# A change to a kernel

A Trainium2 kernel in raw Bass. Each change is traced through the code before it is run; then its result is given, and at the end why.

## The inputs

From the reference program:

~~~python
kernel_name = 'mk_macaron_d1_jaxref_r4_4d12ae'
~~~

The reference program's inputs, by name, type and shape:

~~~text
L0_attn_x: float32 [8, 1024, 256]
L0_attn_maa_x: float32 [256]
L0_attn_maa_w: float32 [256]
L0_attn_maa_k: float32 [256]
L0_attn_maa_v: float32 [256]
L0_attn_maa_r: float32 [256]
L0_attn_maa_g: float32 [256]
L0_attn_maa_w1: float32 [256, 160]
L0_attn_maa_w2: float32 [5, 32, 256]
L0_attn_Wr: float32 [256, 256]
L0_attn_Wk: float32 [256, 256]
L0_attn_Wv: float32 [256, 256]
L0_attn_Wo: float32 [256, 256]
L0_attn_gate_w1: float32 [256, 64]
L0_attn_gate_w2: float32 [64, 256]
L0_attn_time_decay: float32 [256]
L0_attn_decay_w1: float32 [256, 64]
L0_attn_decay_w2: float32 [64, 256]
L0_attn_u: float32 [4, 64]
L0_attn_ln_g: float32 [256]
L0_attn_ln_b: float32 [256]
L0_ffn_router_w: float32 [16, 256]
L0_ffn_router_b: float32 [16]
L0_ffn_w1: float32 [16, 256, 1024]
L0_ffn_b1: float32 [16, 1024]
L0_ffn_w2: float32 [16, 1024, 256]
L0_ffn_b2: float32 [16, 256]
~~~

## The kernel

This version passes the check below. Parts that the changes do not touch are left out, as marked.

~~~python
import concourse.bass as bass
from concourse import mybir
from contextlib import ExitStack
F32 = mybir.dt.float32
F32R = mybir.dt.float32r
U32 = mybir.dt.uint32
ALU = mybir.AluOpType
ACT = mybir.ActivationFunctionType
AX = mybir.AxisListType
P = 128
T = 8192
SEQ = 1024
D = 256
DC = D // P
E = 16
TOPK = 2
CAP = 1280
DFF = 1024
FC = DFF // P
NT = T // P
GQ = 4
NG = NT // GQ
GT = GQ * P
BS = 256
NB = CAP // BS
H = 4
N = 64
LEVELS = 7
SKIP = 1 << 20
def due(value):
    return not isinstance(value, int) or value > 0
def loop(eng, count, step):
    step(0)
    with eng.Fori(1, count) as i:
        step(i)
def loop_with_last(eng, count, step):
    step(0, False)
    with eng.Fori(1, count - 1) as i:
        step(i, False)
    step(count - 1, True)
class Chain:
    def __init__(self, eng, sem, base=0):
        self.eng, self.sem, self.base, self.n = eng, sem, base, 0
    def __call__(self, ins):
        ins.then_inc(self.sem, 1)
        self.n += 1
    def settle(self):
        self.eng.wait_ge(self.sem, self.base + self.n)
def constants(nc, S):
    done, made, zeroed = S.sem("const_loaded"), S.sem("const_made"), S.sem("const_zeroed")
    with nc.Block() as block:
        @block.sync
        def _(sp):
            n = 0
            for dst, src in S.loads:
                sp.dma_start(dst, src).then_inc(done, 16)
                n += 16
            sp.wait_ge(done, n)
            sp.wait_ge(zeroed, 1)
        @block.vector
        def _(dve):
            dve.memset(S.zeros[:, :], 0.0).then_inc(zeroed, 1)
        @block.gpsimd
        def _(pool):
            c = Chain(pool, made)
            c(pool.memset(S.ones[:, :], 1.0))
            c(pool.memset(S.eps[:, 0:1], 1e-5))
            c(pool.memset(S.gidx[:, NT:, :], 0))
            c(pool.memset(S.eps[:, 1:2], 0.00064))
            c(pool.memset(S.ident[:, :], 0.0))
            c(pool.memset(S.before[:, :], 1.0))
            c(pool.iota(S.iota_i[:, :], pattern=[[1, E]], base=0, channel_multiplier=0))
            c.settle()
            c(pool.tensor_copy(S.iota_f[:, :], S.iota_i[:, :]))
            c(pool.affine_select(out=S.ident[:, :], in_=S.ident[:, :], compare_op=ALU.not_equal, fill=1.0,
                                 base=0, pattern=[[-1, P]], channel_multiplier=1))
            c(pool.affine_select(out=S.before[:, :], in_=S.before[:, :], compare_op=ALU.is_gt, fill=0.0,
                                 base=0, pattern=[[1, P]], channel_multiplier=-1))
            c.settle()
def level_masks(nc, S):
    made = S.sem("masks_made")
    with ExitStack() as ctx, nc.Block() as block:
# ... lines 83 to 88 left out
        def _(pool):
            pool.iota(s_i[:, :], pattern=[[0, N]], base=0, channel_multiplier=1).then_inc(iot, 1)
            pool.iota(t_i[:, :], pattern=[[1, N]], base=0, channel_multiplier=0).then_inc(iot, 1)
        @block.vector
        def _(dve):
# ... lines 94 to 111 left out
def layer_norm(dve, c, S, st, mv, rstd, rstd_at, x_tiles, out_tiles, ready):
    for q in range(GQ):
        c(dve.bn_stats(st[:, q, :], x_tiles(q)))
    c.settle()
    S.apart(dve)
    for q in range(GQ):
        c(dve.bn_aggr(mv[:, q, :], st[:, q, :]))
    c.settle()
    dve.sem_inc(S.var_ready, 1)
    dve.wait_ge(S.rstd_ready, rstd_at)
    c(dve.reciprocal(rstd, rstd))
    c.settle()
    for q in range(GQ):
        ins = dve.tensor_scalar(out_tiles(q), x_tiles(q), mv[:, q, 0:1], rstd[:, q:q + 1],
                                ALU.subtract, ALU.mult)
        if q < GQ - 1:
            c(ins)
    ins.then_inc(ready, 1)
def root(act, S, var, eps, out, at):
# ... lines 131 to 137 stand in the diff
        def ps(name, shape):
# ... lines 139 to 171 stand in the diff
        logits_ready = sem("logits_ready")
        counts_ready = sem("counts_ready")
        seen_ready = sem("seen_ready")
        prefix_ready = sem("prefix_ready")
# ... lines 176 to 368 stand in the diff
            return ctx.enter_context(nc.sbuf_tensor(f"{tag}e_{name}", shape, dt))
        def ps(name, shape):
            return ctx.enter_context(nc.psum_tensor(f"{tag}e_{name}", shape, F32))
        def sem(name):
            return S.sem(f"{tag}_{name}")
        HI, LO = 0, 1
        XR = 2
        M = 2 * NB
        HB = FC // 2
        WP = 4
        stage = [sb(f"stage{k}", [P, DFF]) for k in range(2)]
        w1 = [[sb(f"w1_{u}{k}", [P, DC, DFF], F32R) for k in "hl"] for u in range(2)]
        w2 = [[sb(f"w2_{u}{k}", [P, FC, D], F32R) for k in "hl"] for u in range(2)]
        b2 = [sb(f"b2_{u}", [P, D]) for u in range(2)]
        xp = [sb(f"xp{b}", [P, 2, D]) for b in range(XR)]
        xT = [[sb(f"xT{r}{k}", [P, DC, BS], F32R) for k in "hl"] for r in range(2)]
# ... lines 385 to 387 left out
        pT = [ps(f"pT{r}", [P, DC, BS]) for r in range(2)]
# ... lines 389 to 397 left out
        xT_ready = [sem(f"exT_ready{r}") for r in range(2)]
# ... lines 399 to 418 left out
        with nc.Block() as block:
            @block.sync
            def _(sp):
                def weights(i, u, k):
                    if due(part(i, u, k)):
                        sp.wait_ge(w_split[k % 2], part(i, u, k))
# ... lines 425 to 430 left out
                    sp.dma_start(dst, src).then_inc(w_loaded[k % 2], 16)
                for k in range(WP):
                    weights(0, 0, k)
                def step(i, last):
                    for m in range(M):
                        u, b = m // NB, m % NB
                        if due(half(i, m)):
                            sp.wait_ge(xp_used[m % XR], half(i, m))
                        sp.dma_start(xp[m % XR][:, :, :], xp_d[i * M + m]).then_inc(xp_loaded[m % XR], 16)
                        if b == 0:
                            o = m + NB - 1
                            if due(half(i, o) + 1 - M // 2):
                                sp.wait_ge(out_ready[o % 2], half(i, o) + 1 - M // 2)
                            sp.dma_start(b2[u][:, :], S.b2[i * 2 + u].partition_broadcast(P)).then_inc(b2_loaded[u], 16)
                        if b < WP and not (last and u == 1):
                            weights(i, u + 1, b)
                loop_with_last(sp, E // 2, step)
            @block.tensor
            def _(pe):
                def turn(i, m):
                    pe.wait_ge(xp_loaded[m % XR], half(i, m) * 16 + 16)
                    if due(half(i, m)):
                        pe.wait_ge(xT_ready[m % 2], half(i, m))
                    for q in range(2):
                        for k in range(DC):
                            t = pe.transpose(pT[m % 2][:, k, q * P:(q + 1) * P], xp[m % XR][:, q, k * P:(k + 1) * P],
                                             S.ident[:, :])
                    t.then_inc(xp_used[m % XR], 1)
                passes = [(HI, HI), (HI, LO), (LO, HI)]
                def up(i, m):
                    u = m // NB
                    pe.wait_ge(xT_ready[m % 2], half(i, m) + 1)
# ... lines 463 to 491 left out
                def step(i):
                    turn(i, 0)
                    for m in range(M):
                        up(i, m)
                        if m + 1 < M:
                            turn(i, m + 1)
                        if m:
                            down(i, m - 1)
                    down(i, M - 1)
                loop(pe, E // 2, step)
            @block.scalar
            def _(act):
                def step(i):
# ... lines 505 to 507 left out
                    for m in range(M):
                        if due(half(i, m)):
                            act.wait_ge(down_done[m % 2], half(i, m))
                        for f in range(FC):
# ... lines 512 to 516 left out
                            for dst in (h32, hT[m % 2][HI]):
                                t = act.activation(dst[:, f, :], pH[:, f, :], ACT.Gelu,
                                                   bias=S.b1[:, bass.ds(i * (2 * FC) + ((m // NB) * FC + f), 1)])
# ... lines 520 to 525 left out
                for r in range(2):
                    act.wait_ge(stored[r], E // 2 * (M // 2) * 16)
            @block.gpsimd
            def _(pool):
# ... lines 530 to 535 left out
                def step(i, last):
                    for m in range(M):
                        if m % NB < WP and not (last and m >= NB):
                            before = m - m % NB - 1
                            if due(half(i, before) + 1):
                                pool.wait_ge(down_done[before % 2], half(i, before) + 1)
                            weights_high(i, m // NB + 1, m % NB)
                loop_with_last(pool, E // 2, step)
            @block.vector
            def _(dve):
                def weights_low(i, u, k):
                    dve.wait_ge(w_high[k % 2], part(i, u, k) + 1)
                    dve.tensor_tensor(whole(u, k, LO), stage[k % 2][:, :], whole(u, k, HI),
                                      ALU.subtract).then_inc(w_split[k % 2], 1)
                def turned(i, m):
# ... lines 551 to 553 left out
                    dve.tensor_copy(xT[m % 2][HI][:, :, :], pT[m % 2][:, :, :]).then_inc(xT_high[m % 2], 1)
                    dve.wait_ge(xT_high[m % 2], half(i, m) + 1)
                    dve.tensor_tensor(xT[m % 2][LO][:, :, :], pT[m % 2][:, :, :], xT[m % 2][HI][:, :, :],
                                      ALU.subtract).then_inc(xT_ready[m % 2], 1)
                def out(i, m):
# ... lines 559 to 563 left out
                    dve.tensor_tensor(ob[m % 2][:, :, :], pO[m % 2][:, :, :],
                                      b2[m // NB][:, :].unsqueeze(1).to_broadcast([P, 2, D]),
                                      ALU.add).then_inc(out_ready[m % 2], 1)
                for k in range(WP):
                    weights_low(0, 0, k)
                def step(i, last):
                    turned(i, 0)
                    for m in range(M):
                        if due(half(i, m)):
                            dve.wait_ge(down_done[m % 2], half(i, m))
                        for h in range(HB):
                            dve.wait_ge(gelu_done[h], i * M + (m + 1))
                            dve.tensor_tensor(hidden(hT[m % 2][LO], h), hidden(h32, h), hidden(hT[m % 2][HI], h),
                                              ALU.subtract).then_inc(h_split[h], 1)
# ... lines 578 to 585 left out
def combine(nc, S, tag):
    with ExitStack() as ctx:
        CB = 4
        rows = [ctx.enter_context(nc.sbuf_tensor(f"{tag}c_rows{u}", [P, GQ, TOPK, D], F32)) for u in range(CB)]
# ... lines 590 to 596 left out
        with nc.Block() as block:
            @block.vector
            def _(dve):
                def prepare(i, u):
                    dve.tensor_copy(idx[u][:, :, :],
                                    S.gidx[:, bass.ds((i * CB + u) * GQ, GQ), :]).then_inc(idx_ready, 1)
                def step(i, last):
                    for u in range(CB):
                        dve.wait_ge(gathered[u], i * (16 * GQ * TOPK) + 16 * GQ * TOPK)
# ... lines 606 to 620 left out
            def _(pool):
                def step(i):
                    for u in range(CB):
                        pool.wait_ge(idx_ready, i * CB + u + 1)
                        if not isinstance(i, int):
                            pool.wait_ge(added, (i - 1) * (CB * GQ) + (u + 1) * GQ)
                        S.apart(pool)
                        for q in range(GQ):
                            for k in range(TOPK):
                                pool.indirect_dma_start(
                                    rows[u][:, q, k, :], None, S.eout[:, :],
                                    bass.IndirectOffsetOnAxis(ap=idx[u][:, q, k:k + 1], axis=0)
                                ).then_inc(gathered[u], 16)
                loop(pool, NG // CB, step)
            @block.sync
            def _(sp):
                def step(g):
                    sp.wait_ge(added, g * GQ + GQ)
                    sp.dma_start(o_grp[g], S.x_sb[:, bass.ds(g * GQ, GQ), :]).then_inc(out_stored, 16)
                loop(sp, NG, step)
                sp.wait_ge(out_stored, NG * 16)
def mix(nc, S):
    NJ = 36
    NBK = 4
    with ExitStack() as ctx:
        def sb(name, shape, dt=F32):
            return ctx.enter_context(nc.sbuf_tensor(f"m_{name}", shape, dt))
        def sem(name):
            return S.sem(f"m_{name}")
        st = sb("st", [P, GQ, 6])
        mv = sb("mv", [P, GQ, 2])
        rstd = sb("rstd", [P, GQ])
        xT = sb("xT", [P, DC, GT + 1])
# ... lines 654 to 666 left out
        G = sb("G", [P, GQ, D])
# ... lines 668 to 673 left out
        xn = Y2
# ... lines 675 to 682 left out
        S.lev = sb("lev", [P, 6, N], mybir.dt.int32)
        S.diag = sb("diag", [P, N])
# ... lines 685 to 693 left out
        S.ch = sb("ch", [P, 8, DC])
        S.maa_w1 = sb("maa_w1", [P, DC, 160])
        S.maa_w2 = sb("maa_w2", [P, D])
        S.maa_w2g = sb("maa_w2g", [32, D])
        S.Wr, S.Wk, S.Wv, S.Wo = (sb(n, [P, DC, D]) for n in ("Wr", "Wk", "Wv", "Wo"))
        S.gw1 = sb("gw1", [P, DC, N])
        S.gw2 = sb("gw2", [N, D])
        S.dw1 = sb("dw1", [P, DC, N])
        S.dw2 = sb("dw2", [N, D])
        S.ln_g = sb("ln_g", [P, D])
        S.ln_b = sb("ln_b", [P, D])
# ... lines 705 to 710 left out
        xn_ready = sem("xn_ready")
        carry_ready = sem("carry_ready")
        turned = sem("turned")
        xT_ready = sem("xT_ready")
# ... lines 715 to 745 left out
        def before(g, j, last=False):
# ... lines 747 to 751 left out
        def fill(pe, g, j, last=False):
            if due(before(g, j, last)):
                pe.wait_ge(drained[j % NBK], before(g, j, last))
            return B[j % NBK]
# ... lines 756 to 767 left out
        with nc.Block() as block:
            @block.sync
            def _(sp):
                for dst, src in loads:
                    sp.dma_start(dst, src).then_inc(weights_loaded, 16)
            @block.vector
            def _(dve):
# ... lines 775 to 813 left out
                def shift(G):
# ... lines 815 to 879 left out
                def state(g):
                    c = Chain(dve, state_chain, g * (4 * GQ))
                    for q in range(GQ):
# ... lines 883 to 885 left out
                        for r in range(2):
                            for h in range(2):
                                rows = slice(h * N, h * N + N)
# ... lines 889 to 911 left out
                def normalise(g, last):
                    c = Chain(dve, norm_chain, g * NORM + 3)
                    dve.wait_ge(S.rstd_ready, gn_roots(g, last))
                    c(dve.reciprocal(rvar[:, :], rvar[:, :]))
                    c.settle()
                    dve.wait_ge(yc_ready, g + 1)
                    c(dve.tensor_tensor(yh(Y), yh(Y), bc(rvar), ALU.mult))
                    c.settle()
                    dve.tensor_tensor(Y[:, :, :], Y[:, :, :], S.ln_g[:, :].unsqueeze(1).to_broadcast([P, GQ, D]),
                                      ALU.mult).then_inc(yn_ready, 1)
# ... lines 922 to 959 left out
            def _(pool):
# ... lines 961 to 987 left out
                def step(i, last):
                    for u in range(2):
                        g = i * 2 + u
                        end = last and u == 1
                        if not end:
                            for j in range(6):
                                mix_in(g + 1, j)
                        gate(g)
                        if not end:
                            for j in range(6, 10):
                                mix_in(g + 1, j)
                            gather(g + 2, u)
# ... lines 1000 to 1002 left out
            def _(act):
# ... lines 1004 to 1014 left out
                def projections(g):
# ... lines 1016 to 1026 left out
                    for k in range(DC):
                        act.wait_ge(wl_ready, g * 2 + (k + 1))
                        act.activation(rate[k], tot[1][:, :] if k == 0 else xxx[:, 0, :], ACT.Exp).then_inc(achain, 1)
                    act.wait_ge(achain, g * 2 + 2)
                    for k in range(DC):
                        act.activation(W[:, k * GT:(k + 1) * GT], rate[k], ACT.Exp, scale=-1.0).then_inc(w_ready, 1)
                    for j, t in ((V0, V), (G0, G)):
                        for k in range(2):
                            b = full(act, g, j + k)
                            act.copy(t[:, 2 * k:2 * k + 2, :],
                                     b[:, :].rearrange("p (q d) -> p q d", d=D)).then_inc(drained[(j + k) % NBK], 1)
                            emptied(act, g, j + k)
                            act.sem_inc(v_ready if t is V else g_ready, 1)
                def assemble(g):
# ... lines 1041 to 1046 left out
                    act.copy(Af[0:N, :, 0:N], A[0:N, :, :]).then_inc(af_ready, 1)
                    act.copy(Af[N:P, :, N:P], A[N:P, :, :]).then_inc(af_ready, 1)
# ... lines 1049 to 1052 left out
                def outputs(g):
                    for q in range(GQ):
                        b = full(act, g, Y0 + 2 * q)
                        act.copy(Y[:, q, :], b[:, 0:D]).then_inc(drained[(Y0 + 2 * q) % NBK], 1)
                        emptied(act, g, Y0 + 2 * q)
                        act.sem_inc(y_ready, 1)
# ... lines 1059 to 1062 left out
                def gated(g):
                    act.wait_ge(yg_turned, g + 1)
                    act.copy(ygT[:, :, :], PA[:, :, :]).then_inc(ygT_ready, 1)
# ... lines 1066 to 1088 left out
            def _(pe):
                pairs = [(r, h) for r in range(2) for h in range(2)]
                def halves(r, ks, rp):
                    for q in range(GQ):
                        for c in range(2):
                            ts = slice(q * P + c * N, q * P + c * N + N)
                            for h in range(2):
                                rows = slice(h * N, h * N + N)
# ... lines 1097 to 1100 left out
                def turn_in(G):
                    pe.wait_ge(xn_ready, G + 1)
# ... lines 1103 to 1165 left out
                def levels(g):
# ... lines 1167 to 1171 left out
                    for l in range(7):
                        for r in range(2):
# ... lines 1174 to 1180 left out
                            for q in range(GQ):
                                for h in range(2):
                                    rows = slice(h * N, h * N + N)
# ... lines 1184 to 1250 left out
class Shared:
    def __init__(self, nc, ctx):
        self.nc, self.ctx, self.stage_sems = nc, ctx, []
    def sem(self, name):
        s = self.nc.alloc_semaphore(name=name)
        self.stage_sems.append(s)
        return s
    def keep(self):
        self.stage_sems = []
    def end_stage(self):
        self.nc.clear_and_free_semaphores(self.stage_sems)
        self.nc.all_engine_barrier()
        self.stage_sems = []
    def apart(self, eng):
        eng.sem_inc(self.passed, 1)
    def check(self, n, want, what):
        assert n == want, (what, n, want)
def program(nc, x, rwT, rb, w1, b1T, w2, b2, chvec, maa_w1, maa_w2, Wr, Wk, Wv, Wo, gw1, gw2, dw1, dw2,
            ln_g, ln_b, out):
    with ExitStack() as ctx:
        S = Shared(nc, ctx)
        def sb(name, shape, dt=F32):
            return ctx.enter_context(nc.sbuf_tensor(name, shape, dt))
# ... lines 1274 to 1280 stand in the diff
        S.eout = nc.dram_tensor("eout", [E * CAP, D], F32, kind="Internal").ap()
        S.keep()
        S.x_sb = sb("x_sb", [P, NT, D])
        S.gidx = sb("gidx", [P, NT + GQ, TOPK], U32)
        S.gw = sb("gw", [P, NT, TOPK])
        S.b1 = sb("b1", [P, E * FC])
        S.b2 = b2
        S.rb = sb("rb", [P, E])
        S.rwT = sb("rwT", [P, DC, E])
        S.eps = sb("eps", [P, 2])
        S.ident = sb("ident", [P, P])
        S.before = sb("before", [P, P])
        S.ones = sb("ones", [P, P])
        S.iota_i = sb("iota_i", [P, E], mybir.dt.int32)
        S.iota_f = sb("iota_f", [P, E])
        rows = lambda w: w.rearrange("(c p) n -> p c n", p=P)
# ... lines 1297 to 1303 stand in the diff
            for tag in "ab":
                route(nc, S, tag)
                S.end_stage()
                experts(nc, S, tag)
                S.end_stage()
                if tag == "a":
                    mix(nc, S)
                    S.end_stage()
            combine(nc, S, tag)
def kernel(**inputs):
    import numpy as np
    import concourse.bacc as bacc
    from concourse.bass_utils import run_bass_kernel_spmd
    f = lambda k: np.asarray(inputs[k])
    att = lambda k: f("L0_attn_" + k)
    ffn = lambda k: f("L0_ffn_" + k)
    vectors = [att("maa_x"), att("maa_w"), att("maa_k"), att("maa_v"), att("maa_r"), att("maa_g"),
               att("time_decay"), att("u").reshape(-1)]
    arrays = {
        "x": att("x").reshape(T, D),
        "rwT": ffn("router_w").T,
        "rb": ffn("router_b"),
        "w1": ffn("w1"),
        "b1T": ffn("b1").reshape(E, FC, P).transpose(2, 0, 1).reshape(P, E * FC),
# ... lines 1328 to 1344 left out
~~~

## The check

Each version is built for the chip and then run in the instruction-level simulator with its race detector on. The run must end, and the outputs must be finite and agree with the reference within bounds. A version can fail by a data race, a semaphore race, a deadlock, NaN or inf, wrong values, a read of memory that it has not written, or a refusal by the build. The simulator fills memory that was never written with NaN and refuses most reads of bytes that still belong to an earlier tile. The race detector takes semaphore waits and drains, with what follows from them, as order. Queue order serves between TensorE's matmuls and transposes, except in the row-tile case below; on another engine it does not order a compute instruction's write after an earlier compute instruction's read, whatever the distance. It also counts as data races, when nothing orders them, two engines on one PSUM bank and 32-partition quadrant, reads included; two matmuls from different row tiles of one tiling mode into one bank and quadrant; and two Pool instructions in which different Q7 cores both read or both write the same 16 partitions, the cores being counted from each operand's start partition. A wait on an engine's compute instruction covers its earlier compute instructions. Most reads of SBUF or PSUM bytes last written under another tensor's name are refused, padding included.

## Change 1, to the kernel above

~~~diff
--- before.py
+++ after.py
@@ -131,7 +131,6 @@
     act.wait_ge(S.var_ready, at)
     act.activation(out, var, ACT.Sqrt, bias=eps).then_inc(S.rstd_ready, 1)
 def route(nc, S, tag):
-    PER = 76
     with ExitStack() as ctx:
         def sb(name, shape, dt=F32):
             return ctx.enter_context(nc.sbuf_tensor(f"{tag}r_{name}", shape, dt))
@@ -139,33 +138,38 @@
             return ctx.enter_context(nc.psum_tensor(f"{tag}r_{name}", shape, F32))
         def sem(name):
             return S.sem(f"{tag}_{name}")
-        xn = [sb(f"xn{u}", [P, GQ, D]) for u in range(4)]
+        RING = 4
+        xn = [sb(f"xn{u}", [P, GQ, D]) for u in range(RING)]
+        sidx = [sb(f"sidx{u}", [P, GQ, TOPK], U32) for u in range(RING)]
         xT = [sb(f"xT{u}", [P, DC, GT]) for u in range(2)]
-        st = sb("st", [P, 2, GQ, 6])
-        mv = sb("mv", [P, 2, GQ, 2])
-        rstd = sb("rstd", [P, 2, GQ])
+        st = [sb(f"st{u}", [P, GQ, 6]) for u in range(2)]
+        mv = [sb(f"mv{u}", [P, GQ, 2]) for u in range(2)]
+        rstd = [sb(f"rstd{u}", [P, GQ]) for u in range(2)]
+        shift = [sb(f"shift{u}", [P, GQ]) for u in range(2)]
         logit = [sb(f"logit{u}", [P, GQ, E]) for u in range(2)]
         top = [sb(f"top{u}", [P, GQ, 8]) for u in range(2)]
         topi = [sb(f"topi{u}", [P, GQ, 8], U32) for u in range(2)]
         ef = [sb(f"ef{u}", [P, GQ, TOPK]) for u in range(2)]
         oh = [sb(f"oh{u}", [P, GQ * TOPK, E]) for u in range(2)]
         cnt = [sb(f"cnt{u}", [P, GQ, E]) for u in range(2)]
-        sumc = sb("sumc", [P, E])
+        sumc = [sb(f"sumc{u}", [P, E]) for u in range(2)]
         seen = [sb(f"seen{u}", [P, E]) for u in range(2)]
-        pex = [sb(f"pex{u}", [P, GQ * TOPK, E]) for u in range(2)]
-        pos = [sb(f"pos{u}", [P, GQ, TOPK]) for u in range(2)]
-        slot = [sb(f"slot{u}", [P, GQ, TOPK]) for u in range(2)]
-        kept = [sb(f"kept{u}", [P, GQ, TOPK]) for u in range(2)]
-        over = [sb(f"over{u}", [P, GQ, TOPK]) for u in range(2)]
-        sidx = [sb(f"sidx{u}", [P, GQ, TOPK], U32) for u in range(4)]
+        pex = sb("pex", [P, GQ * TOPK, E])
+        pos = sb("pos", [P, GQ, TOPK])
+        slot = sb("slot", [P, GQ, TOPK])
+        kept = sb("kept", [P, GQ, TOPK])
+        over = sb("over", [P, GQ, TOPK])
+        held = sb("held", [P, GQ, TOPK])
         dif = [sb(f"dif{u}", [P, GQ]) for u in range(2)]
         ex = [sb(f"ex{u}", [P, GQ]) for u in range(2)]
-        gt = [sb(f"gt{u}", [P, GQ, TOPK]) for u in range(2)]
-        den = [sb(f"den{u}", [P, GQ]) for u in range(2)]
-        pT = [ps(f"pT{c}", [P, GT]) for c in range(DC)]
-        bank = [ps(f"bank{k}", [P, GT]) for k in range(4)]
-        pL, pC = ([bank[k + u][:, 0:GQ * E].rearrange("p (q e) -> p q e", e=E) for u in range(2)] for k in (0, 2))
-        x_loaded = [sem(f"x_loaded{u}") for u in range(2)]
+        gt = sb("gt", [P, GQ, TOPK])
+        den = sb("den", [P, GQ])
+        pT = [[ps(f"pT{u}{k}", [P, GT]) for k in range(DC)] for u in range(2)]
+        pL = [ps(f"pL{u}", [P, GQ, E]) for u in range(2)]
+        pC = [ps(f"pC{u}", [P, GQ, E]) for u in range(2)]
+        x_loaded = [sem(f"x_loaded{g}") for g in range(NG if tag == "a" else 0)]
+        scattered = [sem(f"scattered{u}") for u in range(RING)]
+        shift_ready = sem("shift_ready")
         xn_ready = sem("xn_ready")
         transposed = sem("transposed")
         xT_ready = sem("xT_ready")
@@ -176,193 +180,221 @@
         dif_ready = sem("dif_ready")
         ex_ready = sem("ex_ready")
         sidx_ready = sem("sidx_ready")
-        scattered = [sem(f"scattered{u}") for u in range(4)]
         chain = sem("route_chain")
         x_grp = S.x.rearrange("(g q p) d -> g p q d", p=P, q=GQ)
+        n_roots = S.n_roots[tag]
+        tiles = lambda g: slice(g * GQ, (g + 1) * GQ)
+        STEPS = range(-2, NG)
+        SLABS = CAP // P
+        slab = S.slots.rearrange("(e j p) d -> j p e d", e=E, p=P)
+        zeroed = [sem(f"zeroed{j}") for j in range(SLABS if tag == "a" else 0)]
         with nc.Block() as block:
             if tag == "a":
                 @block.sync
                 def _(sp):
-                    def fill():
-                        rows = S.slots.rearrange("(a p b) d -> a p (b d)", p=P, b=10)
-                        for a in range(16):
-                            sp.dma_start(rows[a], S.zeros[:, :]).then_inc(S.slots_zeroed, 16)
-                    def step(o):
-                        for pr in range(2):
-                            i = o * 2 + pr
-                            for u in range(2):
-                                if due(i * 16):
-                                    sp.wait_ge(x_loaded[u], i * 16)
-                                sp.dma_start(S.x_sb[:, bass.ds((i * 2 + u) * GQ, GQ), :],
-                                             x_grp[i * 2 + u]).then_inc(x_loaded[u], 16)
-                            if isinstance(o, int) and pr == 0:
-                                fill()
-                    loop(sp, NG // 4, step)
+                    def fill(j):
+                        sp.dma_start(slab[j], S.zeros[:, :].unsqueeze(1).to_broadcast([P, E, D])).then_inc(zeroed[j], 16)
+                    for g in range(NG):
+                        sp.dma_start(S.x_sb[:, tiles(g), :], x_grp[g]).then_inc(x_loaded[g], 16)
+                        for j in range(3 * g, min(3 * g + 3, SLABS)):
+                            fill(j)
             @block.vector
             def _(dve):
+                c = Chain(dve, chain)
+                def statistics(g):
+                    u = g % 2
+                    if tag == "a":
+                        dve.wait_ge(x_loaded[g], 16)
+                    for q in range(GQ):
+                        c(dve.bn_stats(st[u][:, q, :], S.x_sb[:, g * GQ + q, :]))
+                    c.settle()
+                    if g >= 2:
+                        dve.wait_ge(xn_ready, g - 1)
+                    S.apart(dve)
+                    for q in range(GQ):
+                        c(dve.bn_aggr(mv[u][:, q, :], st[u][:, q, :]))
+                    c.settle()
+                    dve.sem_inc(S.var_ready, 1)
+                def scale(g):
+                    u = g % 2
+                    dve.wait_ge(S.rstd_ready, n_roots + g + 1)
+                    c(dve.reciprocal(rstd[u][:, :], rstd[u][:, :]))
+                    c.settle()
+                    dve.scalar_tensor_tensor(out=shift[u][:, :], in0=mv[u][:, :, 0], scalar=-1.0, in1=rstd[u][:, :],
+                                             op0=ALU.mult, op1=ALU.mult).then_inc(shift_ready, 1)
+                def choose(g):
+                    u = g % 2
+                    dve.wait_ge(logits_ready, g + 1)
+                    c(dve.tensor_tensor(logit[u][:, :, :], pL[u][:, :, :],
+                                        S.rb[:, :].unsqueeze(1).to_broadcast([P, GQ, E]), ALU.add))
+                    c.settle()
+                    S.apart(dve)
+                    for q in range(GQ):
+                        c(dve.max(top[u][:, q, :], logit[u][:, q, :]))
+                    c.settle()
+                    S.apart(dve)
+                    for q in range(GQ):
+                        c(dve.max_index(topi[u][:, q, :], top[u][:, q, :], logit[u][:, q, :]))
+                    if g >= 2:
+                        dve.wait_ge(ex_ready, g - 1)
+                    dve.tensor_tensor(dif[u][:, :], top[u][:, :, 1], top[u][:, :, 0],
+                                      ALU.subtract).then_inc(dif_ready, 1)
+                    c.settle()
+                    c(dve.tensor_copy(ef[u][:, :, :], topi[u][:, :, 0:TOPK]))
+                    c.settle()
+                    c(dve.tensor_tensor(
+                        oh[u][:, :, :],
+                        S.iota_f[:, :].unsqueeze(1).to_broadcast([P, GQ * TOPK, E]),
+                        ef[u][:, :, :].rearrange("p q k -> p (q k)").unsqueeze(2).to_broadcast([P, GQ * TOPK, E]),
+                        ALU.is_equal))
+                    c.settle()
+                    ohk = oh[u][:, :, :].rearrange("p (q k) e -> p q k e", k=TOPK)
+                    if g >= 2:
+                        dve.wait_ge(prefix_ready, g - 1)
+                    dve.tensor_tensor(cnt[u][:, :, :], ohk[:, :, 0, :], ohk[:, :, 1, :],
+                                      ALU.add).then_inc(counts_ready, 1)
+                    if g + 1 < NG:
+                        dve.wait_ge(counts_ready, g + 1)
+                        c(dve.tensor_reduce(sumc[u][:, :], cnt[u][:, :, :].rearrange("p q e -> p e q"),
+                                            AX.X, ALU.add))
+                        c.settle()
+                        if g >= 1:
+                            dve.wait_ge(prefix_ready, g)
+                        dve.wait_ge(seen_ready, g + 1)
+                        dve.tensor_tensor(seen[1 - u][:, :], seen[u][:, :], sumc[u][:, :],
+                                          ALU.add).then_inc(seen_ready, 1)
+                def assign(g):
+                    u = g % 2
+                    dve.wait_ge(prefix_ready, g + 1)
+                    ohk = oh[u][:, :, :].rearrange("p (q k) e -> p q k e", k=TOPK)
+                    c(dve.tensor_tensor(pex[:, :, :].rearrange("p (q k) e -> p q k e", k=TOPK), ohk,
+                                        pC[u][:, :, :].unsqueeze(2).to_broadcast([P, GQ, TOPK, E]), ALU.mult))
+                    c.settle()
+                    c(dve.tensor_reduce(pos[:, :, :].rearrange("p q k -> p (q k)"), pex[:, :, :], AX.X, ALU.add))
+                    c.settle()
+                    c(dve.tensor_scalar(over[:, :, :], pos[:, :, :], float(CAP), float(SKIP), ALU.is_ge, ALU.mult))
+                    c(dve.scalar_tensor_tensor(out=slot[:, :, :], in0=ef[u][:, :, :], scalar=float(CAP),
+                                               in1=pos[:, :, :], op0=ALU.mult, op1=ALU.add))
+                    c(dve.tensor_scalar(held[:, :, :], pos[:, :, :], float(CAP - 1), None, ALU.min))
+                    c(dve.tensor_scalar(kept[:, :, :], pos[:, :, :], float(CAP), None, ALU.is_lt))
+                    c.settle()
+                    if g >= RING:
+                        dve.wait_ge(scattered[g % RING], g // RING * (16 * GQ * TOPK))
+                    dve.tensor_tensor(sidx[g % RING][:, :, :], slot[:, :, :], over[:, :, :],
+                                      ALU.add).then_inc(sidx_ready, 1)
+                    c(dve.scalar_tensor_tensor(out=S.gidx[:, tiles(g), :], in0=ef[u][:, :, :], scalar=float(CAP),
+                                               in1=held[:, :, :], op0=ALU.mult, op1=ALU.add))
+                    dve.wait_ge(ex_ready, g + 1)
+                    c(dve.tensor_scalar(den[:, :], ex[u][:, :], 1.0, None, ALU.add))
+                    c.settle()
+                    c(dve.reciprocal(gt[:, :, 0], den[:, :]))
+                    c.settle()
+                    c(dve.tensor_tensor(gt[:, :, 1], gt[:, :, 0], ex[u][:, :], ALU.mult))
+                    c.settle()
+                    c(dve.tensor_tensor(gt[:, :, :], gt[:, :, :], kept[:, :, :], ALU.mult))
+                    c.settle()
+                    c(dve.scalar_tensor_tensor(out=den[:, :], in0=gt[:, :, 0], scalar=1e-9,
+                                               in1=gt[:, :, 1], op0=ALU.add, op1=ALU.add))
+                    c.settle()
+                    c(dve.reciprocal(den[:, :], den[:, :]))
+                    c.settle()
+                    c(dve.tensor_scalar(den[:, :], den[:, :], 0.5, None, ALU.mult))
+                    c.settle()
+                    c(dve.tensor_tensor(S.gw[:, tiles(g), :], gt[:, :, :],
+                                        den[:, :].unsqueeze(2).to_broadcast([P, GQ, TOPK]), ALU.mult))
+                    c.settle()
                 dve.memset(seen[0][:, :], 0.0).then_inc(seen_ready, 1)
-                def step(o):
-                    for pr in range(2):
-                        i = o * 2 + pr
-                        c = Chain(dve, chain, i * PER)
-                        for u in range(2):
-                            if tag == "a":
-                                dve.wait_ge(x_loaded[u], i * 16 + 16)
-                            if due(o * (16 * GQ * TOPK)):
-                                dve.wait_ge(scattered[2 * pr + u], o * (16 * GQ * TOPK))
-                            if due(i * 2):
-                                dve.wait_ge(transposed, i * 2)
-                            layer_norm(dve, c, S, st[:, u], mv[:, u], rstd[:, u, :], i * 2 + (u + 1 + S.n_roots[tag]),
-                                       lambda q: S.x_sb[:, (i * 2 + u) * GQ + q, :],
-                                       lambda q: xn[2 * pr + u][:, q, :], xn_ready)
-                        for u in range(2):
-                            dve.wait_ge(logits_ready, i * 2 + u + 1)
-                            c(dve.tensor_tensor(logit[u][:, :, :], pL[u][:, :, :],
-                                                S.rb[:, :].unsqueeze(1).to_broadcast([P, GQ, E]), ALU.add))
-                            c.settle()
-                            S.apart(dve)
-                            for q in range(GQ):
-                                c(dve.max(top[u][:, q, :], logit[u][:, q, :]))
-                            c.settle()
-                            S.apart(dve)
-                            for q in range(GQ):
-                                c(dve.max_index(topi[u][:, q, :], top[u][:, q, :], logit[u][:, q, :]))
-                            if due(i * 2 + u):
-                                dve.wait_ge(ex_ready, i * 2 + u)
-                            dve.tensor_tensor(dif[u][:, :], top[u][:, :, 1], top[u][:, :, 0],
-                                              ALU.subtract).then_inc(dif_ready, 1)
-                            c.settle()
-                            c(dve.tensor_copy(ef[u][:, :, :], topi[u][:, :, 0:TOPK]))
-                            c.settle()
-                            c(dve.tensor_tensor(
-                                oh[u][:, :, :],
-                                S.iota_f[:, :].unsqueeze(1).to_broadcast([P, GQ * TOPK, E]),
-                                ef[u][:, :, :].rearrange("p q k -> p (q k)").unsqueeze(2).to_broadcast([P, GQ * TOPK, E]),
-                                ALU.is_equal))
-                            c.settle()
-                            ohk = oh[u][:, :, :].rearrange("p (q k) e -> p q k e", k=TOPK)
-                            if due(i * 2):
-                                dve.wait_ge(prefix_ready, i * 2)
-                            dve.tensor_tensor(cnt[u][:, :, :], ohk[:, :, 0, :], ohk[:, :, 1, :],
-                                              ALU.add).then_inc(counts_ready, 1)
-                            dve.wait_ge(counts_ready, i * 2 + u + 1)
-                            c(dve.tensor_reduce(sumc[:, :], cnt[u][:, :, :].rearrange("p q e -> p e q"),
-                                                AX.X, ALU.add))
-                            c.settle()
-                            if u == 1:
-                                dve.wait_ge(prefix_ready, i * 2 + 1)
-                            dve.wait_ge(seen_ready, i * 2 + u + 1)
-                            dve.tensor_tensor(seen[1 - u][:, :], seen[u][:, :], sumc[:, :],
-                                              ALU.add).then_inc(seen_ready, 1)
-                        for u in range(2):
-                            dve.wait_ge(prefix_ready, i * 2 + u + 1)
-                            pexk = pex[u][:, :, :].rearrange("p (q k) e -> p q k e", k=TOPK)
-                            ohk = oh[u][:, :, :].rearrange("p (q k) e -> p q k e", k=TOPK)
-                            c(dve.tensor_tensor(pexk, ohk, pC[u][:, :, :].unsqueeze(2).to_broadcast([P, GQ, TOPK, E]),
-                                                ALU.mult))
-                            c.settle()
-                            c(dve.tensor_reduce(pos[u][:, :, :].rearrange("p q k -> p (q k)"), pex[u][:, :, :],
-                                                AX.X, ALU.add))
-                            c.settle()
-                            c(dve.tensor_scalar(kept[u][:, :, :], pos[u][:, :, :], float(CAP), None, ALU.is_lt))
-                            c(dve.tensor_scalar(over[u][:, :, :], pos[u][:, :, :], float(CAP), float(SKIP),
-                                                ALU.is_ge, ALU.mult))
-                            c(dve.scalar_tensor_tensor(out=slot[u][:, :, :], in0=ef[u][:, :, :], scalar=float(CAP),
-                                                       in1=pos[u][:, :, :], op0=ALU.mult, op1=ALU.add))
-                            c.settle()
-                            dve.tensor_tensor(sidx[2 * pr + u][:, :, :], slot[u][:, :, :], over[u][:, :, :],
-                                              ALU.add).then_inc(sidx_ready, 1)
-                            c(dve.tensor_scalar(S.gidx[:, bass.ds((i * 2 + u) * GQ, GQ), :], slot[u][:, :, :],
-                                                float(E * CAP - 1), None, ALU.min))
-                            dve.wait_ge(ex_ready, i * 2 + u + 1)
-                            c(dve.tensor_scalar(den[u][:, :], ex[u][:, :], 1.0, None, ALU.add))
-                            c.settle()
-                            c(dve.reciprocal(gt[u][:, :, 0], den[u][:, :]))
-                            c.settle()
-                            c(dve.tensor_tensor(gt[u][:, :, 1], gt[u][:, :, 0], ex[u][:, :], ALU.mult))
-                            c.settle()
-                            c(dve.tensor_tensor(gt[u][:, :, :], gt[u][:, :, :], kept[u][:, :, :], ALU.mult))
-                            c.settle()
-                            c(dve.scalar_tensor_tensor(out=den[u][:, :], in0=gt[u][:, :, 0], scalar=1e-9,
-                                                       in1=gt[u][:, :, 1], op0=ALU.add, op1=ALU.add))
-                            c.settle()
-                            c(dve.reciprocal(den[u][:, :], den[u][:, :]))
-                            c.settle()
-                            c(dve.tensor_scalar(den[u][:, :], den[u][:, :], 0.5, None, ALU.mult))
-                            c.settle()
-                            c(dve.tensor_tensor(S.gw[:, bass.ds((i * 2 + u) * GQ, GQ), :], gt[u][:, :, :],
-                                                den[u][:, :].unsqueeze(2).to_broadcast([P, GQ, TOPK]), ALU.mult))
-                        S.check(c.n, PER, tag + "route")
-                loop(dve, NG // 4, step)
+                for s in STEPS:
+                    if s + 2 < NG:
+                        statistics(s + 2)
+                    if 0 <= s + 1 < NG:
+                        choose(s + 1)
+                    if s + 2 < NG:
+                        scale(s + 2)
+                    if s >= 0:
+                        assign(s)
             @block.tensor
             def _(pe):
-                def step(o):
-                    for pr in range(2):
-                        i = o * 2 + pr
-                        for u in range(2):
-                            pe.wait_ge(xn_ready, i * 2 + u + 1)
-                            if due(i * 2 + u):
-                                pe.wait_ge(xT_ready, i * 2 + u)
-                            for q in range(GQ):
-                                for k in range(DC):
-                                    t = pe.transpose(pT[k][:, q * P:(q + 1) * P], xn[2 * pr + u][:, q, k * P:(k + 1) * P],
-                                                     S.ident[:, :])
-                            t.then_inc(transposed, 1)
-                        for u in range(2):
-                            pe.wait_ge(xT_ready, i * 2 + u + 1)
-                            for q in range(GQ):
-                                for k in range(DC):
-                                    t = pe.matmul(pL[u][:, q, :], xT[u][:, k, q * P:(q + 1) * P], S.rwT[:, k, :],
-                                                  start=(k == 0), stop=(k == DC - 1))
-                            t.then_inc(logits_ready, 1)
-                        for u in range(2):
-                            pe.wait_ge(counts_ready, i * 2 + u + 1)
-                            pe.wait_ge(seen_ready, i * 2 + u + 1)
-                            pe.matmul(pC[u][:, :, :], S.before[:, :], cnt[u][:, :, :], start=True, stop=False)
-                            for j in range(GQ - 1):
-                                pe.matmul(pC[u][:, j + 1:, :], S.ones[:, :],
-                                          cnt[u][:, j:j + 1, :].to_broadcast([P, GQ - 1 - j, E]),
-                                          start=False, stop=False)
-                            pe.matmul(pC[u][:, :, :], S.ones[:, :],
-                                      seen[u][:, :].unsqueeze(1).to_broadcast([P, GQ, E]),
-                                      start=False, stop=True).then_inc(prefix_ready, 1)
-                loop(pe, NG // 4, step)
+                def prefix(g):
+                    u = g % 2
+                    pe.wait_ge(counts_ready, g + 1)
+                    pe.wait_ge(seen_ready, g + 1)
+                    pe.matmul(pC[u][:, :, :], S.before[:, :], cnt[u][:, :, :], start=True, stop=False)
+                    for j in range(GQ - 1):
+                        pe.matmul(pC[u][:, j + 1:, :], S.ones[:, :],
+                                  cnt[u][:, j:j + 1, :].to_broadcast([P, GQ - 1 - j, E]), start=False, stop=False)
+                    pe.matmul(pC[u][:, :, :], S.ones[:, :], seen[u][:, :].unsqueeze(1).to_broadcast([P, GQ, E]),
+                              start=False, stop=True).then_inc(prefix_ready, 1)
+                def turn(g):
+                    u = g % 2
+                    pe.wait_ge(xn_ready, g + 1)
+                    if g >= 2:
+                        pe.wait_ge(xT_ready, g - 1)
+                    for q in range(GQ):
+                        for k in range(DC):
+                            t = pe.transpose(pT[u][k][:, q * P:(q + 1) * P], xn[g % RING][:, q, k * P:(k + 1) * P],
+                                             S.ident[:, :])
+                    t.then_inc(transposed, 1)
+                def logits(g):
+                    u = g % 2
+                    pe.wait_ge(xT_ready, g + 1)
+                    for q in range(GQ):
+                        for k in range(DC):
+                            t = pe.matmul(pL[u][:, q, :], xT[u][:, k, q * P:(q + 1) * P], S.rwT[:, k, :],
+                                          start=(k == 0), stop=(k == DC - 1))
+                    t.then_inc(logits_ready, 1)
+                for s in STEPS:
+                    if 0 <= s + 1 < NG:
+                        prefix(s + 1)
+                    if s + 2 < NG:
+                        turn(s + 2)
+                        logits(s + 2)
             @block.scalar
             def _(act):
-                def step(o):
-                    for pr in range(2):
-                        i = o * 2 + pr
-                        for u in range(2):
-                            root(act, S, mv[:, u, :, 1], S.eps[:, 0:1], rstd[:, u], i * 2 + (u + 1 + S.n_roots[tag]))
-                        for u in range(2):
-                            act.wait_ge(transposed, i * 2 + u + 1)
-                            if due(i * 2):
-                                act.wait_ge(logits_ready, i * 2)
-                            act.copy(xT[u][:, 0, :], pT[0][:, :])
-                            act.copy(xT[u][:, 1, :], pT[1][:, :]).then_inc(xT_ready, 1)
-                        for u in range(2):
-                            act.wait_ge(dif_ready, i * 2 + u + 1)
-                            act.activation(ex[u][:, :], dif[u][:, :], ACT.Exp).then_inc(ex_ready, 1)
-                loop(act, NG // 4, step)
+                def normalise(g):
+                    u = g % 2
+                    act.wait_ge(shift_ready, g + 1)
+                    if g >= RING:
+                        act.wait_ge(scattered[g % RING], g // RING * (16 * GQ * TOPK))
+                    for q in range(GQ):
+                        t = act.activation(xn[g % RING][:, q, :], S.x_sb[:, g * GQ + q, :], ACT.Identity,
+                                           bias=shift[u][:, q:q + 1], scale=rstd[u][:, q:q + 1])
+                    t.then_inc(xn_ready, 1)
+                def copy_turned(g):
+                    u = g % 2
+                    act.wait_ge(transposed, g + 1)
+                    if g >= 2:
+                        act.wait_ge(logits_ready, g - 1)
+                    act.copy(xT[u][:, 0, :], pT[u][0][:, :])
+                    act.copy(xT[u][:, 1, :], pT[u][1][:, :]).then_inc(xT_ready, 1)
+                for s in STEPS:
+                    if s + 2 < NG:
+                        g = s + 2
+                        root(act, S, mv[g % 2][:, :, 1], S.eps[:, 0:1], rstd[g % 2][:, :], n_roots + g + 1)
+                    if 0 <= s + 1 < NG:
+                        g = s + 1
+                        act.wait_ge(dif_ready, g + 1)
+                        act.activation(ex[g % 2][:, :], dif[g % 2][:, :], ACT.Exp).then_inc(ex_ready, 1)
+                    if s + 2 < NG:
+                        normalise(s + 2)
+                        copy_turned(s + 2)
             @block.gpsimd
             def _(pool):
-                pool.wait_ge(S.slots_zeroed, 16 * 16)
-                def step(o):
-                    for pr in range(2):
-                        i = o * 2 + pr
-                        for u in range(2):
-                            pool.wait_ge(xn_ready, i * 2 + u + 1)
-                            pool.wait_ge(sidx_ready, i * 2 + u + 1)
-                            S.apart(pool)
-                            for q in range(GQ):
-                                for k in range(TOPK):
-                                    pool.indirect_dma_start(
-                                        S.slots[:, :], bass.IndirectOffsetOnAxis(ap=sidx[2 * pr + u][:, q, k:k + 1], axis=0),
-                                        xn[2 * pr + u][:, q, :], None, bounds_check=E * CAP - 1,
-                                        oob_is_err=False).then_inc(scattered[2 * pr + u], 16)
-                loop(pool, NG // 4, step)
-                for u in range(4):
-                    pool.wait_ge(scattered[u], NG // 4 * 16 * GQ * TOPK)
+                for g in range(NG):
+                    u = g % RING
+                    pool.wait_ge(xn_ready, g + 1)
+                    pool.wait_ge(sidx_ready, g + 1)
+                    S.apart(pool)
+                    for q in range(GQ):
+                        if tag == "a" and g * GQ + q < SLABS:
+                            pool.wait_ge(zeroed[g * GQ + q], 16)
+                        for k in range(TOPK):
+                            pool.indirect_dma_start(
+                                S.slots[:, :], bass.IndirectOffsetOnAxis(ap=sidx[u][:, q, k:k + 1], axis=0),
+                                xn[u][:, q, :], None, bounds_check=E * CAP - 1,
+                                oob_is_err=False).then_inc(scattered[u], 16)
+                for u in range(RING):
+                    pool.wait_ge(scattered[u], NG // RING * 16 * GQ * TOPK)
 def experts(nc, S, tag):
     with ExitStack() as ctx:
         def sb(name, shape, dt=F32):
@@ -1274,7 +1306,6 @@
         S.var_ready = S.sem("var_ready")
         S.rstd_ready = S.sem("rstd_ready")
         S.passed = S.sem("passed")
-        S.slots_zeroed = S.sem("slots_zeroed")
         S.n_roots = {"a": 0, "mix": NG, "b": 3 * NG}
         S.x, S.w1, S.w2, S.out = x, w1, w2, out
         S.slots = nc.dram_tensor("slots", [E * CAP, D], F32, kind="Internal").ap()
@@ -1297,7 +1328,7 @@
         S.loads = [(S.b1[:, :], b1T), (S.rb[:, :], rb.partition_broadcast(P)), (S.rwT[:, :, :], rows(rwT))]
         S.mix_weights = (chvec, rows(maa_w1), maa_w2, [rows(w) for w in (Wr, Wk, Wv, Wo)], rows(gw1), gw2,
                          rows(dw1), dw2, ln_g, ln_b)
-        with nc.sbuf_tensor("zeros", [P, 2560], F32) as zeros:
+        with nc.sbuf_tensor("zeros", [P, D], F32) as zeros:
             S.zeros = zeros
             constants(nc, S)
             S.end_stage()
~~~

### Trace

1. The hunks in order.
- `PER` goes; route becomes a Python-unrolled pipeline over `STEPS = range(-2, NG)`.
- Buffers: `xn`, `sidx` ring of 4; `st`, `mv`, `rstd`, `shift`, `sumc` by parity; `pex`, `pos`, `slot`, `kept`, `over`, `held`, `gt`, `den` single.
- PSUM: `pT` becomes four [P, 512] tensors; `pL`, `pC` become four [P, 4, 16] tensors instead of slices of whole-bank tensors.
- Semaphores: `x_loaded[g]` (16), `zeroed[j]` (10), `shift_ready`; `S.slots_zeroed` goes.
- SP: one slab fill per 128 slots of every expert, interleaved with the x loads.
- DVE, PE, ACT and Pool bodies: reordered. Normalisation moves to ACT; `gidx` uses `held`.
- `zeros` shrinks from [P, 2560] to [P, 256].

2. Zero fill. `slab` covers rows e*1280 + j*128 + p, so 10 slabs × 16 experts × 128 = 20480 rows, all of `slots`. The source is [P, 256] broadcast to [P, 16, 256], matching `slab[j]`. The `with` on `zeros` encloses the `for tag` loop by indentation, so its bytes live on.

`j in range(3 * g, min(3 * g + 3, SLABS))` gives 0–2, 3–5, 6–8, 9, then nothing.

3. Could a scatter meet a later fill? Pool waits only `zeroed[g * GQ + q]` before tile t = 4g+q. A token's two experts differ, so a tile adds at most 128 per expert. The position is exclusive (`S.before` strict, plus earlier tiles), so tile t reaches at most 128t+127, which lies in slabs 0..t. Pool has by then waited for zeroed[0] to zeroed[t]: at t=0 slab 0, at t=5 slabs 0–5, from t=9 all ten. A slot at or past 1280 gets +2^20 and is dropped by `bounds_check`. The order holds by addresses. The passing code also leaves scatters into `slots` unordered with each other, so the address must be taken per row for that form too.

4. Statistics and roots. ACT writes `rstd[u]` in `root(g)`, which ACT read in `normalise(g-2)`; queue order would not order that. DVE does `dve.wait_ge(xn_ready, g - 1)` before `dve.sem_inc(S.var_ready, 1)`, and `root` waits for that increment. For g=2 the wait is 1, normalise(0). For g=15 it is 14, normalise(13). `shift` and `mv` are rewritten after the same wait. `st[u]` was read by an aggregation already settled.

Root values are n_roots+g+1: 1 to 16 in "a" and 49 to 64 in "b", which fits `"mix": NG, "b": 3 * NG`.

5. `shift` = -mean·rstd, and ACT computes rstd·x + shift, the same normalisation. Pointer scale and bias are legal: the Trainium skill's ScalarE page names per-partition operands for both. `shift_ready` sits on the scalar_tensor_tensor after the settled reciprocal, so both operands are written. ACT gets `x_sb` through DVE's `x_loaded` wait and then `shift_ready`.

6. The `xn` ring. For g=4, ACT waits scattered[0] ≥ 128: group 0 makes 8 DMAs × 16 = 128. For g=15 it waits scattered[3] ≥ 384, three groups. The next increments come only after group g itself, so the count is exact. PE's read of xn by turn(g-4) is closed by `act.wait_ge(transposed, g + 1)` in copy_turned(g-4), earlier on ACT. `sidx` has the same wait on DVE.

7. Transposes and logits. turn(g) rewrites `pT[u]` after xT_ready g-1, so copy(g-2) is done. copy_turned(g) rewrites `xT[u]` after logits_ready g-1. logits(g) rewrites `pL[u]`, read by choose(g-2). There is no direct wait, but turn(g) waits xn_ready g+1, hence shift_ready g+1, hence DVE's scale(g), which follows choose(g-1) and the settled choose(g-2). That chain closes it.

8. Counts. The memset makes seen_ready 1; choose(0) makes it 2. choose(g) waits g+1, prefix(g) waits g+1. Writing `seen[1-u]` follows `prefix_ready, g`, so prefix(g-1)'s read is over. `sumc[u]` was read by choose(g-2), covered by the seen_ready wait in choose(g-1). `cnt[u]` waits prefix_ready g-1. At g=15 the running sum is skipped; prefix(15) needs seen_ready 16, which choose(14) supplies.

9. Assign. `pC[u]` is rewritten by prefix(g) after counts_ready g+1, from choose(g), which follows the settled assign(g-2). Are single `slot`, `over`, `ef` safe though the `sidx` write is not in the chain? Later chained instructions are settled, and a wait covers earlier ones. `ex[u]` is rewritten after dif_ready g+1, which follows assign(g-2). `den` and `gt` steps each settle.

`held` is written and settled before `gidx`. e*1280 + min(pos, 1279) stays inside expert e; overflow rows carry `kept` = 0, so the output value does not move.

10. Deadlock. Step -2: DVE statistics(0), ACT root(0), DVE scale(0), ACT normalise(0), PE turn(0), ACT copy, PE logits(0). Step -1: statistics(1), root(1), choose(0), Exp(0), scale(1), normalise(1), with prefix(0) before turn(1) on PE. In a middle step s=5, choose(6) needs logits(6) of step 4; normalise(7) waits scattered group 3, whose sidx came from assign(3) at step 3. Last, s=15 runs only assign(15) with prefix(15) from step 14. No cycle appears.

11. Space and build. SBUF shrinks: single buffers and 9 KiB less in `zeros` exceed the additions. PSUM: four `pT` tensors fill 4 banks. With a bank each, `pL` and `pC` make 8 banks, exactly 16 KiB. Semaphores are about 45 for the stage.

12. Do the four 256-byte tensors take a bank each? Packed into one bank, DVE's read of `pC[s%2]` in assign(s) could overlap PE's logits(s+2), which nothing orders after it; the skill's PSUM page calls that a collision. The removed lines took a whole bank per tensor explicitly; the new ones leave it to the raw allocator, whose rounding no printed line states. This stays the one open point.

13. Stage end: Pool waits all `scattered` at 4 × 128 = 512, and has met every `zeroed`; DVE met every `x_loaded`. The semaphores clear after completion.

14. Weighing: no printed line yields a certain fault. The riskiest new access by logic is a scatter while later slabs are filling, closed by `pool.wait_ge(zeroed[g * GQ + q], 16)` with the 128-per-tile bound. The remaining risk is PSUM placement of `pL` and `pC`, which would be a bank race. The forecast is a pass, with that race second.

Verdict before the run: it passes the check (chance of passing: 69 in 100).

### Result

The version passed the check. It also gave the right result on a Trainium2 chip.

## Why change 1 passed

A near version produced NaN or inf:

~~~text
NonfiniteError: slots has 43264 nan elements, 66.015625%
~~~

From that version to this one:

~~~diff
--- before.py
+++ after.py
@@ -48,5 +48,5 @@
         self.eng.wait_ge(self.sem, self.base + self.n)
 def constants(nc, S):
-    done, made = S.sem("const_loaded"), S.sem("const_made")
+    done, made, zeroed = S.sem("const_loaded"), S.sem("const_made"), S.sem("const_zeroed")
     with nc.Block() as block:
         @block.sync
@@ -57,4 +57,8 @@
                 n += 16
             sp.wait_ge(done, n)
+            sp.wait_ge(zeroed, 1)
+        @block.vector
+        def _(dve):
+            dve.memset(S.zeros[:, :], 0.0).then_inc(zeroed, 1)
         @block.gpsimd
         def _(pool):
@@ -182,10 +186,17 @@
         tiles = lambda g: slice(g * GQ, (g + 1) * GQ)
         STEPS = range(-2, NG)
+        SLABS = CAP // P
+        slab = S.slots.rearrange("(e j p) d -> j p e d", e=E, p=P)
+        zeroed = [sem(f"zeroed{j}") for j in range(SLABS if tag == "a" else 0)]
         with nc.Block() as block:
             if tag == "a":
                 @block.sync
                 def _(sp):
+                    def fill(j):
+                        sp.dma_start(slab[j], S.zeros[:, :].unsqueeze(1).to_broadcast([P, E, D])).then_inc(zeroed[j], 16)
                     for g in range(NG):
                         sp.dma_start(S.x_sb[:, tiles(g), :], x_grp[g]).then_inc(x_loaded[g], 16)
+                        for j in range(3 * g, min(3 * g + 3, SLABS)):
+                            fill(j)
             @block.vector
             def _(dve):
@@ -376,4 +387,6 @@
                     S.apart(pool)
                     for q in range(GQ):
+                        if tag == "a" and g * GQ + q < SLABS:
+                            pool.wait_ge(zeroed[g * GQ + q], 16)
                         for k in range(TOPK):
                             pool.indirect_dma_start(
@@ -1316,15 +1329,17 @@
         S.mix_weights = (chvec, rows(maa_w1), maa_w2, [rows(w) for w in (Wr, Wk, Wv, Wo)], rows(gw1), gw2,
                          rows(dw1), dw2, ln_g, ln_b)
-        constants(nc, S)
-        S.end_stage()
-        for tag in "ab":
-            route(nc, S, tag)
+        with nc.sbuf_tensor("zeros", [P, D], F32) as zeros:
+            S.zeros = zeros
+            constants(nc, S)
             S.end_stage()
-            experts(nc, S, tag)
-            S.end_stage()
-            if tag == "a":
-                mix(nc, S)
+            for tag in "ab":
+                route(nc, S, tag)
                 S.end_stage()
-        combine(nc, S, tag)
+                experts(nc, S, tag)
+                S.end_stage()
+                if tag == "a":
+                    mix(nc, S)
+                    S.end_stage()
+            combine(nc, S, tag)
 def kernel(**inputs):
     import numpy as np
~~~

The easiest place to break is `slots`. It is an Internal DRAM tensor, and the scatter writes only routed rows, while each expert owns all `CAP` = 1280. The rule comes from the check: the simulator fills memory that was never written with NaN.

`sp.dma_start(slab[j], S.zeros[:, :].unsqueeze(1).to_broadcast([P, E, D])).then_inc(zeroed[j], 16)` keeps it right. Ten slabs of 16 × 128 rows cover all 20480 rows. `pool.wait_ge(zeroed[g * GQ + q], 16)` puts a slab's zeros before any scatter that can land in it: tile t reaches position 128t + 127 at most. Pool meets all ten waits, so the fill has also landed before the stage ends.

The near version lacks the fill, the waits and the `zeros` tensor. Its message counts 43264 NaN elements, 66.015625 %, which makes 65536 elements: one 256-row block of 256 columns, the size of an `xp` tile. So 169 of 256 rows were never written. The reader is likely `sp.dma_start(xp[m % XR][:, :, :], xp_d[i * M + m])`; the message names only `slots`. Pass "b" does not refill; its unrouted rows hold finite values left from pass "a".

The trace in hindsight. Step 9 lists `ef` with the single buffers: the code keeps two by parity, and a single one would be overwritten by `choose(s + 1)` before `assign(s)` reads it. Steps 2 and 3 decide it: full coverage of `slots`, and the 128-rows-per-tile bound that makes slab-by-slab waits sufficient; step 13 adds that Pool meets every `zeroed`. The trace weighed the fill as an ordering risk and did not say that without it `experts` reads unwritten rows, nor quote the `memset` of `S.zeros` that supplies the source.

Step 12 left open how `pL` and `pC` are placed. The pass settles that doubt for the simulator, since its detector counts bank conflicts, and the correct run on the chip showed no harm from it. Step 3's reading that scatters are judged by the rows they address is likewise consistent with the pass, though the detector's form is not printed.

To carry over. When a bulk zero fill is split into slabs overlapped with a scatter, check that the slabs cover every row the next stage reads, that each scatter waits for every slab it can reach, and that all fills are awaited before that stage.
